# A change to a kernel

A Trainium2 kernel in raw Bass. Each change is traced through the code before it is run; then its result is given, and at the end why.

## The inputs

From the reference program:

~~~python
kernel_name = 'mk_adj_preln_d2_adj_r2_3a23d5'
_drawn_inputs = setup_inputs
def setup_inputs(seed: int=0):
    np.random.seed(seed)
    _w = jnp.asarray
    def _rec_inputs():
        import jax
        import jax.numpy as jnp
        _gk = jax.random.key(seed)
        x = -0.000929 + 1 * jax.random.normal(jax.random.fold_in(_gk, 1), (4096, 128), jnp.float32)
        _a = jax.random.bernoulli(jax.random.fold_in(_gk, 2), 0.00390625, (4096, 4096))
        _a = jnp.logical_or(_a, jnp.eye(4096, dtype=bool))
        _af = _a.astype(jnp.float32)
        adj = _af
        return (x, adj)
    x, adj = _rec_inputs()
    def _L0_gnn_setup():
        import jax, jax.numpy as jnp
        import numpy as np
        N, DIN, DOUT = (4096, 128, 128)
        NEG = -9000000000000000.0
        ALPHA = 0.2
        key = jax.random.key(seed)
        kx, ka, kw, ks, kr = jax.random.split(key, 5)
        X = jax.random.normal(kx, (N, DIN), dtype=jnp.float32)
        A = (jax.random.uniform(ka, (N, N)) < 0.01).astype(jnp.float32)
        A = A.at[jnp.arange(N), jnp.arange(N)].set(1.0)
        lim_w = float(np.sqrt(6.0 / (DIN + DOUT)))
        W = jax.random.uniform(kw, (DOUT, DIN), jnp.float32, -lim_w, lim_w)
        b = jnp.zeros((DOUT,), jnp.float32)
        lim_a = float(np.sqrt(6.0 / (DOUT + 1)))
        a_s = jax.random.uniform(ks, (DOUT, 1), jnp.float32, -lim_a, lim_a)
        a_r = jax.random.uniform(kr, (DOUT, 1), jnp.float32, -lim_a, lim_a)
        return {'X': X, 'A': A, 'W': W, 'b': b, 'a_s': a_s, 'a_r': a_r}
    _L0_gnn_all = _L0_gnn_setup()
    _L0_gnn_in = {k: v for k, v in _L0_gnn_all.items() if k in ('W', 'b', 'a_s', 'a_r')}
    del _L0_gnn_all
    def _L1_gnn_setup():
        import jax, jax.numpy as jnp
        import numpy as np
        N, D = (4096, 128)
        EDGE_PROB = 0.005
        COS_EPS = 1e-08
        key = jax.random.key(seed)
        kx, ka = jax.random.split(key)
        x = jax.random.normal(kx, (N, D), dtype=jnp.float32)
        adj = (jax.random.uniform(ka, (N, N)) < EDGE_PROB).astype(jnp.float32)
        return {'t': jnp.float32(0.0), 'x': x, 'adj': adj, 'alpha': jnp.float32(0.5), 'beta': jnp.float32(1.0)}
    _L1_gnn_all = _L1_gnn_setup()
    _L1_gnn_in = {k: v for k, v in _L1_gnn_all.items() if k in ('t', 'alpha', 'beta')}
    del _L1_gnn_all
    return {'x': x, 'adj': adj, 'L0_gnn_W': _L0_gnn_in['W'], 'L0_gnn_b': _L0_gnn_in['b'], 'L0_gnn_a_s': _L0_gnn_in['a_s'], 'L0_gnn_a_r': _L0_gnn_in['a_r'], 'L1_gnn_t': _L1_gnn_in['t'], 'L1_gnn_alpha': _L1_gnn_in['alpha'], 'L1_gnn_beta': _L1_gnn_in['beta']}
def setup_inputs(seed=0):
    import zlib
    import numpy as np
    out = dict(_drawn_inputs(seed))
    spreads = {'L0_gnn_b': (0.0, 0.1)}
    factors = {}
    for name, (base, spread) in spreads.items():
        noise = np.random.default_rng([zlib.crc32(name.encode()), seed]).standard_normal(out[name].shape)
        drawn = base * np.exp(spread * noise) if base else spread * noise
        out[name] = jnp.asarray(drawn.astype(out[name].dtype))
    for name, factor in factors.items():
        out[name] = (out[name] * factor).astype(out[name].dtype)
    return out
~~~

## The kernel

This version passes the check below.

~~~python
from contextlib import ExitStack
import concourse.bass as bass
from concourse import mybir
ALU = mybir.AluOpType
ACT = mybir.ActivationFunctionType
F32 = mybir.dt.float32
F16 = mybir.dt.float16
BF16 = mybir.dt.bfloat16
U8 = mybir.dt.uint8
U16 = mybir.dt.uint16
AX = mybir.AxisListType
P = 128
SLOPE = 0.2
LN_EPS = 1e-5
COS_EPS = 1e-8
HN_SCALE = 256.0
DH_SCALE = 1024.0
H_SCALE = 64.0
EDGE = 4.0
Y_SCALE = 16.0
def gat_then_cosine_diffusion(nc, x, adjT, WT, params, out):
    N, D = x.shape
    T = N // P
    CW = 1024
    C = N // CW
    R = CW // P
    HW = CW // 2
    RH = R // 2
    A = D + 1
    BK = 3
    NT = C * T
    SLOTS = 4
    ASLOTS = 4
    TP = T // 2
    assert D == P and N == C * CW
    assert T * EDGE < 256
    def bank(r):
        return r // BK, (r % BK) * A
    BANKS = [(k, min(BK, R - BK * k)) for k in range((R + BK - 1) // BK)]
    def wait(engine, semaphore, value):
        if not (isinstance(value, int) and value <= 0):
            engine.wait_ge(semaphore, value)
    with ExitStack() as ctx:
        def sb(name, shape, dt=F32):
            return ctx.enter_context(nc.sbuf_tensor(name, shape, dt))
        def sem(name):
            return ctx.enter_context(nc.semaphore(name))
        adj8 = sb("adj8", [P, NT, CW], U8)
        stage = sb("stage", [P, SLOTS, CW])
        cbuf = sb("cbuf", [P, T * A])
        gbuf = sb("gbuf", [P, T, A])
        res = sb("res", [P, T, D])
        wt = sb("wt", [P, 2, CW])
        degs = sb("degs", [P, 2, HW], U16)
        degb = sb("degb", [P, CW], BF16)
        ident = sb("ident", [P, P])
        ones = sb("ones", [1, P])
        ones16 = sb("ones16", [P, P], F16)
        onesb = sb("onesb", [P, 2], BF16)
        hcol = sb("hcol", [P, R], F16)
        bst = sb("bst", [P, R, 6])
        mv = sb("mv", [P, 2, R, 2])
        pow_in = sb("pow_in", [P, 3, T])
        rstd = sb("rstd", [P, T])
        dis = sb("dis", [P, T])
        invn = sb("invn", [P, T])
        half = sb("half", [P, T])
        nmr = sb("nmr", [P, T])
        ssq = sb("ssq", [P, T])
        disd = sb("disd", [P, T])
        vj = sb("vj", [P, T])
        gj = sb("gj", [P, T])
        rden = sb("rden", [P, R])
        sc = sb("sc", [P, 16])
        (C_RMAX, C_RTOP, C_M8R, C_M2R, C_MBS, C_BAS, C_EMA, C_SIG, C_MSIG,
         C_BSC, C_NB, C_E0, C_AS, C_T) = range(14)
        def col(k):
            return sc[:, k:k + 1]
        def row(ap, t):
            return ap[:, bass.ds(t, 1), :].squeeze(1)
        def flat(ap):
            return ap.rearrange("p a b -> p (a b)")
        SHIFT = 16
        cb = cbuf[:, SHIFT:SHIFT + N]
        h1 = cbuf[:, SHIFT:SHIFT + N].rearrange("p (t d) -> p t d", d=D)
        hp = cbuf[:, :].bitcast(F16)[:, 0:T * (2 * D + 1)].rearrange("p (t a) -> p t a", a=2 * D + 1)
        late = flat(adj8[:, NT - T:NT, :]).bitcast(F32)
        h0 = late[:, 0:T * D].rearrange("p (t d) -> p t d", d=D)
        h0T = late[:, T * D:2 * T * D]
        wk = flat(adj8[:, NT - T - 4:NT - T, :]).bitcast(F32)
        par_sb = wk[:, 0:4 * P + 4]
        w_sb, as_sb, bc_sb = wk[:, 0:P], wk[:, P:2 * P], wk[:, 2 * P:3 * P]
        ar_as = wk[:, 3 * P:3 * P + 2]
        alpha, beta = wk[:, 3 * P + 2:3 * P + 3], wk[:, 3 * P + 3:3 * P + 4]
        brow = wk[:, 3 * P + 4:4 * P + 5]
        wtr = wk[:, 4 * P + 8:4 * P + 8 + A]
        ws_sb = wk[:, 6 * P:7 * P]
        adj_pairs = flat(adj8[:, :, :]).bitcast(U16).rearrange("p (n i) -> p n i", i=HW)
        dh = flat(stage[:, :, :]).bitcast(F16).rearrange("p (t k d) -> p t k d", k=2, d=D)
        yp = flat(stage[:, 0:2, :]).bitcast(F16).rearrange("p (b k i) -> p b k i", b=2, k=2)
        fin = flat(stage[:, 2:4, :])[:, 0:R * A].rearrange("p (r a) -> p r a", a=A)
        hnT = flat(gbuf[:, :, :])[:, 0:N].bitcast(F16).rearrange("p (k i) -> p k i", k=2)
        hn = flat(degs[:, :, :]).bitcast(F32).rearrange("p (t d) -> p t d", d=D)
        tot = degb[:, :].bitcast(F32)[:, 0:A]
        a16 = wt[:, 0, :].bitcast(BF16).rearrange("p (s i) -> p s i", s=ASLOTS)
        hparts = wt[:, 1, :].bitcast(F16).rearrange("p (k t d) -> p k t d", k=2, d=D)
        ps = ctx.enter_context(nc.psum_tensor("ps", [P, 8, 512], F32))
        def area(k):
            return flat(ps[:, 2 * k:2 * k + 2, :])
        def first_bank(c):
            return 4 * (c % 2)
        def acc(fb, r, width):
            b, o = bank(r)
            return ps[:, fb + b, o:o + width]
        def accs(fb, k, n):
            return ps[:, fb + k, 0:n * A].rearrange("p (r a) -> p r a", a=A)
        x_loaded = [sem(f"x_loaded{q}") for q in range(C)]
        w_loaded = sem("w_loaded")
        stage_loaded = [sem(f"stage_loaded{s}") for s in range(SLOTS)]
        adj_kept = sem("adj_kept")
        consts_ready = sem("consts_ready")
        pow_asked = sem("pow_asked")
        pow_done = sem("pow_done")
        dve_step = sem("dve_step")
        wprod_ready = sem("wprod_ready")
        wprod_kept = sem("wprod_kept")
        nmr_ready = sem("nmr_ready")
        h0_ready = [sem(f"h0_ready{q}") for q in range(C)]
        h0T_psum = sem("h0T_psum")
        h0T_ready = sem("h0T_ready")
        H_psum = sem("H_psum")
        H_kept = sem("H_kept")
        s_psum = sem("s_psum")
        rmax_part = sem("rmax_part")
        rmax_row = sem("rmax_row")
        rmax_one = sem("rmax_one")
        rmax_all = sem("rmax_all")
        shift_ready = sem("shift_ready")
        vg_ready = sem("vg_ready")
        c_raw = sem("c_raw")
        scal_ready = sem("scal_ready")
        g_ready = sem("g_ready")
        c_ready = sem("c_ready")
        p_ready = sem("p_ready")
        p_used = sem("p_used")
        count_step = sem("count_step")
        degb_ready = sem("degb_ready")
        deg_psum = sem("deg_psum")
        acc_free = sem("acc_free")
        h1_ready = sem("h1_ready")
        ssq_ready = sem("ssq_ready")
        dh_hi = sem("dh_hi")
        dh_lo = sem("dh_lo")
        a16_dve = sem("a16_dve")
        a16_act = sem("a16_act")
        a16_used = sem("a16_used")
        d_free = [sem(f"d_free{k}") for k in range(2)]
        d_step = sem("d_step")
        hn_ready = sem("hn_ready")
        hnT_psum = sem("hnT_psum")
        hnT_hi = sem("hnT_hi")
        hnT_lo = sem("hnT_lo")
        hp_hi = sem("hp_hi")
        hp_ready = sem("hp_ready")
        tot_psum = sem("tot_psum")
        z_ready = sem("z_ready")
        q_ready = sem("q_ready")
        y_ready = sem("y_ready")
        yhi_ready = sem("yhi_ready")
        ylo_ready = sem("ylo_ready")
        y_used = sem("y_used")
        fin_step = sem("fin_step")
        out_ready = sem("out_ready")
        stored = sem("stored")
        xt = x.rearrange("(t p) d -> p t d", p=P)
        ot = out.rearrange("(t p) d -> p t d", p=P)
        at = adjT.rearrange("(t p) (c i) -> c t p i", p=P, i=CW)
        POW_LN0 = [q + 1 for q in range(C)]
        def POW_DIS(c):
            return C + 2 * c + 1
        def POW_LN1(c):
            return C + 2 * c + 2
        POW_NORM = 3 * C + 1
        block = ctx.enter_context(nc.Block())
        @block.sync
        def _(sp):
            sp.dma_start(par_sb, params).then_inc(w_loaded, 16)
            sp.dma_start(wtr[:, 0:D], WT).then_inc(w_loaded, 16)
            for q in range(C):
                sp.dma_start(res[:, q * R:(q + 1) * R, :], xt[:, q * R:(q + 1) * R, :]).then_inc(x_loaded[q], 16)
            def load(c, g, first):
                for s in range(SLOTS):
                    if not first:
                        sp.wait_ge(adj_kept, c * T + g * SLOTS + s - (SLOTS - 1))
                    sp.dma_start(stage[:, s, :], at[c, g * SLOTS + s]).then_inc(stage_loaded[s], 16)
            load(0, 0, True)
            with sp.Fori(1, T // SLOTS) as g:
                load(0, g, False)
            with sp.Fori(1, C) as c:
                with sp.Fori(0, T // SLOTS) as g:
                    load(c, g, False)
            for c in range(C):
                sp.wait_ge(out_ready, c + 1)
                sp.dma_start(ot[:, c * R:(c + 1) * R, :], res[:, c * R:(c + 1) * R, :]).then_inc(stored, 16)
            sp.wait_ge(stored, 16 * C)
        @block.gpsimd
        def _(pool):
            pool.memset(ident[:, :], 0.0).then_inc(consts_ready, 1)
            pool.memset(half[:, :], -0.5).then_inc(consts_ready, 1)
            pool.memset(ones[:, :], 1.0).then_inc(consts_ready, 1)
            pool.memset(ones16[:, :], 1.0).then_inc(consts_ready, 1)
            pool.memset(onesb[:, :], 1.0).then_inc(consts_ready, 1)
            pool.memset(hcol[:, :], H_SCALE).then_inc(consts_ready, 1)
            pool.wait_ge(consts_ready, 6)
            pool.affine_select(out=ident[:, :], in_=ident[:, :], compare_op=ALU.not_equal, fill=1.0, base=0,
                               pattern=[[-1, P]], channel_multiplier=1).then_inc(consts_ready, 1)
            chunk_cols = [slice(q * R, (q + 1) * R) for q in range(C)]
            asks = [(rstd, 0, w) for w in chunk_cols]
            for w in chunk_cols:
                asks += [(dis, 1, w), (rstd, 0, w)]
            asks.append((invn, 2, slice(0, T)))
            for k, (dst, src, w) in enumerate(asks):
                pool.wait_ge(pow_asked, k + 1)
                nc.gpsimd.tensor_tensor(dst[:, w], pow_in[:, src, w], half[:, w], ALU.pow).then_inc(pow_done, 1)
        @block.scalar
        def _(act):
            def normalize(dst, t):
                return nc.scalar.activation(dst, res[:, t, :], ACT.Relu, bias=nmr[:, t:t + 1], scale=rstd[:, t:t + 1])
            act.wait_ge(wprod_ready, 1)
            nc.scalar.activation(wtr[:, D:A], ps[:, 7, 128:129], ACT.Copy).then_inc(wprod_kept, 1)
            nc.scalar.activation(brow[:, D:A], ps[:, 7, 130:131], ACT.Copy).then_inc(wprod_kept, 1)
            nc.scalar.activation(col(C_BAS), ps[:, 7, 131:132], ACT.Copy).then_inc(wprod_kept, 1)
            nc.scalar.activation(ws_sb, ps[:, 7, 0:P], ACT.Copy).then_inc(wprod_kept, 1)
            nc.scalar.activation(col(C_EMA), alpha, ACT.Exp, scale=-1.0).then_inc(scal_ready, 1)
            for q in range(C):
                act.wait_ge(h0T_psum, q + 1)
                nc.scalar.activation(h0T[:, q * CW:(q + 1) * CW], area(q % 2), ACT.Copy).then_inc(h0T_ready, 1)
                if q % 2 == 0:
                    act.wait_ge(nmr_ready, q // 2 + 1)
                    for t in range(R):
                        ins = normalize(h0[:, (q + 1) * R + t, :], (q + 1) * R + t)
                    ins.then_inc(h0_ready[q + 1], 1)
            act.wait_ge(shift_ready, 1)
            nc.scalar.activation(gj[:, :], gbuf[:, :, D], ACT.Exp, bias=col(C_M2R), scale=SLOPE).then_inc(vg_ready, 1)
            nc.scalar.activation(vj[:, :], gbuf[:, :, D], ACT.Exp, bias=col(C_M8R), scale=1 - SLOPE).then_inc(vg_ready, 1)
            def c_exp(q):
                act.wait_ge(s_psum, q + 1)
                nc.scalar.activation(cb[:, q * CW:(q + 1) * CW], area(0 if q == 0 else 2), ACT.Exp, bias=col(C_MBS),
                                     scale=-(1 - SLOPE)).then_inc(c_raw, 1)
            def keep(g):
                for s in range(SLOTS):
                    act.wait_ge(stage_loaded[s], 16 * g + 16)
                    nc.scalar.activation(adj8[:, g * SLOTS + s, :], stage[:, s, :], ACT.Copy,
                                         scale=EDGE).then_inc(adj_kept, 1)
            GC = T // SLOTS
            c_exp(0)
            nc.scalar.activation(col(C_E0), col(C_NB), ACT.Exp).then_inc(scal_ready, 1)
            for q in range(1, C):
                keep(2 * q - 2)
                keep(2 * q - 1)
                c_exp(q)
            def norm1(c):
                act.wait_ge(nmr_ready, C // 2 + 1 + c)
                for t in range(c * R, (c + 1) * R):
                    ins = normalize(h1[:, t, :], t)
                ins.then_inc(h1_ready, 1)
            AHEAD = 5
            with act.Fori(2 * C - 2, GC + AHEAD) as g:
                keep(g)
            act.wait_ge(g_ready, C)
            act.wait_ge(c_ready, C)
            for c in range(C - 1):
                norm1(c)
                with act.Fori((c + 1) * GC + AHEAD, min((c + 2) * GC + AHEAD, C * GC)) as g:
                    keep(g)
            def dis_h(q):
                act.wait_ge(pow_done, POW_DIS(q))
                for t in range(q * R, (q + 1) * R):
                    ins = nc.scalar.activation(dh[:, t, 0, :], h1[:, t, :], ACT.Copy, scale=dis[:, t:t + 1])
                ins.then_inc(dh_hi, 1)
            def squares(q):
                act.wait_ge(h1_ready, q + 1)
                if q >= 1:
                    act.wait_ge(ssq_ready, q)
                for t in range(R):
                    ins = nc.scalar.activation(area(1)[:, t * D:(t + 1) * D], h1[:, q * R + t, :], ACT.Square,
                                               accum_out=ssq[:, q * R + t:q * R + t + 1])
                ins.then_inc(ssq_ready, 1)
            act.wait_ge(adj_kept, NT)
            for q in range(C - 1):
                dis_h(q)
            act.wait_ge(acc_free, C - 1)
            for q in range(C - 1):
                squares(q)
            def widen(c, hf, g):
                for s in range(ASLOTS // 2, ASLOTS):
                    k = (2 * c + hf) * T + g * ASLOTS + s
                    wait(act, a16_used, k - (ASLOTS - 1))
                    nc.scalar.activation(a16[:, s, :], adj8[:, c * T + g * ASLOTS + s, hf * HW:(hf + 1) * HW],
                                         ACT.Copy).then_inc(a16_act, 1)
            def make_hn(c, hf):
                for t in range(RH):
                    tile = c * R + hf * RH + t
                    ins = nc.scalar.activation(hn[:, t, :], row(h1, tile), ACT.Copy, scale=invn[:, bass.ds(tile, 1)])
                ins.then_inc(hn_ready, 1)
            def hnT_high(sub, hf):
                act.wait_ge(hnT_psum, sub)
                w = bass.ds((sub - 1) * HW, HW)
                nc.scalar.activation(hnT[:, 0, w], ps[:, 4 + hf, :], ACT.Copy).then_inc(hnT_hi, 1)
            def beside_diffusion(c, hf):
                sub = 2 * c + hf
                first = isinstance(c, int) and sub == 0
                widen(c, hf, 0)
                if first:
                    widen(c, hf, 1)
                    norm1(C - 1)
                    act.wait_ge(h1_ready, C)
                    dis_h(C - 1)
                    squares(C - 1)
                else:
                    hnT_high(sub, 1 - hf)
                    widen(c, hf, 1)
                    make_hn(c, hf)
                if hf == 1:
                    nc.scalar.activation(hparts[:, 0, :, :], h1[:, bass.ds(c * R, R), :], ACT.Copy,
                                         scale=H_SCALE).then_inc(hp_hi, 1)
                for g in range(2, GC):
                    widen(c, hf, g)
                    if first and g == 5:
                        act.wait_ge(pow_done, POW_NORM)
                        act.wait_ge(degb_ready, C)
                        make_hn(c, hf)
            act.wait_ge(p_used, NT)
            beside_diffusion(0, 0)
            beside_diffusion(0, 1)
            with act.Fori(1, C) as c:
                beside_diffusion(c, 0)
                beside_diffusion(c, 1)
            hnT_high(2 * C, 1)
            def expo(n, par):
                act.wait_ge(z_ready, n + 1)
                nc.scalar.activation(area(par), area(par), ACT.Exp, bias=col(C_NB),
                                     scale=col(C_BSC)).then_inc(q_ready, 1)
            def y_high(n, par):
                act.wait_ge(y_ready, n + 1)
                wait(act, y_used, n - 1)
                nc.scalar.activation(yp[:, par, 0, :], wt[:, par, :], ACT.Copy,
                                     scale=Y_SCALE).then_inc(yhi_ready, 1)
            act.wait_ge(a16_used, 2 * NT)
            expo(0, 0)
            expo(1, 1)
            y_high(0, 0)
            expo(2, 0)
            y_high(1, 1)
            with act.Fori(1, NT // 2 - 1) as k:
                expo(2 * k + 1, 1)
                y_high(2 * k, 0)
                expo(2 * k + 2, 0)
                y_high(2 * k + 1, 1)
            expo(NT - 1, 1)
            y_high(NT - 2, 0)
            y_high(NT - 1, 1)
        @block.tensor
        def _(pe):
            pe.wait_ge(w_loaded, 16 * 2)
            pe.matmul(ps[:, 7, 0:P], w_sb, as_sb, start=True, stop=True)
            pe.matmul(ps[:, 7, 128:129], w_sb, ar_as[:, 0:1], start=True, stop=True)
            pe.matmul(ps[:, 7, 130:132], bc_sb, ar_as, start=True, stop=True).then_inc(wprod_ready, 1)
            pe.wait_ge(consts_ready, 7)
            def turn_h0(q):
                pe.wait_ge(h0_ready[q], 1)
                if q >= 2:
                    pe.wait_ge(h0T_ready, q - 1)
                for t in range(R):
                    mm = pe.transpose(area(q % 2)[:, t * P:(t + 1) * P], h0[:, q * R + t, :], ident[:, :])
                mm.then_inc(h0T_psum, 1)
            turn_h0(0)
            for q in range(C):
                if q + 1 < C:
                    turn_h0(q + 1)
                pe.wait_ge(h0T_ready, q + 1)
                if q == 0:
                    pe.wait_ge(wprod_kept, 4)
                if q >= 1:
                    pe.wait_ge(H_kept, q)
                for t in range(R):
                    mm = pe.matmul(acc(4, t, A), h0T[:, (q * R + t) * P:(q * R + t + 1) * P], wtr,
                                   start=True, stop=True)
                mm.then_inc(H_psum, 1)
            def scores(q):
                for f in range(CW // 512):
                    mm = pe.matmul(ps[:, (0 if q == 0 else 4) + f, :], ws_sb,
                                   h0T[:, q * CW + f * 512:q * CW + (f + 1) * 512], start=True, stop=True)
                mm.then_inc(s_psum, 1)
            scores(0)
            pe.wait_ge(rmax_part, 1)
            pe.transpose(ps[0:1, 7, 256:256 + P], col(C_RMAX), ident[:, :]).then_inc(rmax_row, 1)
            pe.wait_ge(rmax_one, 1)
            pe.matmul(ps[:, 7, 400:401], ones[:, :], sc[0:1, C_RTOP:C_RTOP + 1],
                      start=True, stop=True).then_inc(rmax_all, 1)
            def attend(c, k, first=False):
                fb = first_bank(c)
                for par in range(2):
                    n = c * T + 2 * k + par
                    pe.wait_ge(p_ready, n + 1)
                    for r in range(R):
                        mm = pe.matmul(acc(fb, r, A), wt[:, par, r * P:(r + 1) * P], gbuf[:, 2 * k + par, :],
                                       start=first and par == 0 and r % BK == 0, stop=False, skip_group_check=True)
                    mm.then_inc(p_used, 1)
            def degrees(c):
                pe.wait_ge(degb_ready, c + 1)
                for r in range(R):
                    mm = pe.matmul(ps[:, first_bank(c) + 3, r:r + 1], degb[:, r * P:(r + 1) * P], onesb[:, 0:1],
                                   start=r == 0, stop=r == R - 1, skip_group_check=True)
                mm.then_inc(deg_psum, 1)
            for c in range(C):
                if c >= 2:
                    pe.wait_ge(acc_free, c - 1)
                attend(c, 0, True)
                if c == 0:
                    for q in range(1, C):
                        if q >= 2:
                            pe.wait_ge(c_raw, q)
                        scores(q)
                        pe.wait_ge(g_ready, q + 1)
                        attend(c, q)
                    rest = C
                else:
                    attend(c, 1)
                    degrees(c - 1)
                    rest = 2
                with pe.Fori(rest // 2, TP // 2) as kk:
                    attend(c, 2 * kk)
                    attend(c, 2 * kk + 1)
            degrees(C - 1)
            def diffuse(c, hf, t):
                k = (2 * c + hf) * (T // 2) + (t // ASLOTS) * (ASLOTS // 2) + t % (ASLOTS // 2) + 1
                pe.wait_ge(a16_dve if t % ASLOTS < ASLOTS // 2 else a16_act, k)
                if t % R == 0:
                    pe.wait_ge(dh_lo, t // R + 1)
                for r in range(RH):
                    mm = pe.matmul(ps[:, 2 * hf + r // 2, (r % 2) * 2 * D:(r % 2 + 1) * 2 * D],
                                   a16[:, t % ASLOTS, r * P:(r + 1) * P], dh[:, t, :, :].rearrange("p k d -> p (k d)"),
                                   start=t == 0 and r % 2 == 0, stop=t == T - 1, skip_group_check=True)
                mm.then_inc(a16_used, 1)
            def diffuse_half(c, hf):
                pe.wait_ge(d_free[hf], c + 1)
                for t in range(T - ASLOTS):
                    diffuse(c, hf, t)
                pe.wait_ge(hn_ready, 2 * c + hf + 1)
                for t in range(RH):
                    mm = pe.transpose(ps[:, 4 + hf, t * P:(t + 1) * P], hn[:, t, :], ident[:, :])
                mm.then_inc(hnT_psum, 1)
                for t in range(T - ASLOTS, T):
                    diffuse(c, hf, t)
            with pe.Fori(0, C) as c:
                diffuse_half(c, 0)
                pe.wait_ge(ssq_ready, C)
                diffuse_half(c, 1)
            def cosine(c, t, n, par):
                wait(pe, y_ready, n - 1)
                if isinstance(n, int) and n < 2:
                    pe.wait_ge(d_free[par], C + 1)
                for a, b in ((0, 0), (0, 1), (1, 0)):
                    for f in range(CW // 512):
                        mm = pe.matmul(ps[:, 2 * par + f, :], hnT[:, a, bass.ds(t * P, P)],
                                       hnT[:, b, bass.ds(c * CW + f * 512, 512)],
                                       start=(a, b) == (0, 0), stop=a == 1, skip_group_check=True)
                mm.then_inc(z_ready, 1)
            def weigh(t, n, par, first=False):
                pe.wait_ge(ylo_ready, n + 1)
                for r in range(R):
                    hi, lo = (yp[:, par, k, r * P:(r + 1) * P] for k in range(2))
                    pe.matmul(acc(4, r, A), hi, hp[:, t, 0:A], start=first and r % BK == 0, stop=False,
                              skip_group_check=True)
                    pe.matmul(acc(4, r, D), hi, hp[:, t, A:A + D], start=False, stop=False, skip_group_check=True)
                    mm = pe.matmul(acc(4, r, A), lo, hp[:, t, 0:A], start=False, stop=False, skip_group_check=True)
                mm.then_inc(y_used, 1)
            cosine(0, 0, 0, 0)
            cosine(0, 1, 1, 1)
            pe.wait_ge(hnT_lo, 2 * C)
            pe.wait_ge(hp_ready, C)
            for t in range(T):
                pe.matmul(ps[:, 7, 0:A], ones16[:, :], hp[:, t, 0:A], start=(t == 0), stop=False, skip_group_check=True)
                mm = pe.matmul(ps[:, 7, 0:D], ones16[:, :], hp[:, t, A:A + D], start=False, stop=(t == T - 1),
                               skip_group_check=True)
            mm.then_inc(tot_psum, 1)
            cosine(0, 2, 2, 0)
            AHEAD = 3
            for c in range(C):
                for t in range(4):
                    n = c * T + t
                    cosine(c, t + AHEAD, n + AHEAD, (t + AHEAD) % 2)
                    if t == 0 and c >= 1:
                        pe.wait_ge(acc_free, C + c)
                    weigh(t, n, t % 2, t == 0)
                with pe.Fori(1, T // 4 - 1) as g:
                    for s in range(4):
                        cosine(c, 4 * g + s + AHEAD, c * T + 4 * g + s + AHEAD, (s + AHEAD) % 2)
                        weigh(4 * g + s, c * T + 4 * g + s, s % 2)
                for t in range(T - 4, T):
                    n = c * T + t
                    if t + AHEAD < T:
                        cosine(c, t + AHEAD, n + AHEAD, (t + AHEAD) % 2)
                    elif c + 1 < C:
                        cosine(c + 1, t + AHEAD - T, n + AHEAD, (t + AHEAD) % 2)
                    weigh(t, n, t % 2)
        @block.vector
        def _(dve):
            class Chain:
                def __init__(self, semaphore, base=0):
                    self.semaphore, self.base, self.k = semaphore, base, 0
                def link(self, ins):
                    self.k += 1
                    ins.then_inc(self.semaphore, 1)
                    dve.wait_ge(self.semaphore, self.base + self.k)
            pro = Chain(dve_step)
            def statistics(c, m=0):
                for t in range(R):
                    ins = nc.vector.bn_stats(bst[:, t, :], res[:, c * R + t, :])
                pro.link(ins)
                for t in range(R):
                    ins = nc.vector.bn_aggr(mv[:, m, t, :], bst[:, t, :])
                pro.link(ins)
                nc.vector.tensor_scalar(pow_in[:, 0, c * R:(c + 1) * R], mv[:, m, :, 1], LN_EPS, None,
                                        ALU.add).then_inc(pow_asked, 1)
            def mean_shift(c, answer, m=0):
                dve.wait_ge(pow_done, answer)
                w = slice(c * R, (c + 1) * R)
                nc.vector.scalar_tensor_tensor(out=nmr[:, w], in0=mv[:, m, :, 0], scalar=-1.0, in1=rstd[:, w],
                                               op0=ALU.mult, op1=ALU.mult).then_inc(nmr_ready, 1)
            def center(q, m):
                w = slice(q * R, (q + 1) * R)
                pro.link(nc.vector.tensor_tensor(h0[:, w, :], res[:, w, :],
                                                 mv[:, m, :, 0:1].broadcast_to([P, R, D]), ALU.subtract))
            def norm0(q):
                dve.wait_ge(pow_done, POW_LN0[q])
                w = slice(q * R, (q + 1) * R)
                nc.vector.scalar_tensor_tensor(
                    out=h0[:, w, :], in0=h0[:, w, :], scalar=0.0, in1=rstd[:, w].unsqueeze(2).broadcast_to([P, R, D]),
                    op0=ALU.max, op1=ALU.mult).then_inc(h0_ready[q], 1)
            def keep_H(q):
                dve.wait_ge(H_psum, q + 1)
                for k, n in BANKS:
                    t0 = q * R + k * BK
                    ins = nc.vector.tensor_tensor(gbuf[:, t0:t0 + n, :], accs(4, k, n),
                                                  brow.unsqueeze(1).broadcast_to([P, n, A]), ALU.add)
                ins.then_inc(H_kept, 1)
            dve.wait_ge(x_loaded[0], 16)
            statistics(0, 0)
            center(0, 0)
            norm0(0)
            dve.wait_ge(x_loaded[1], 16)
            statistics(1, 1)
            dve.wait_ge(x_loaded[2], 16)
            statistics(2, 0)
            mean_shift(1, POW_LN0[1], 1)
            center(2, 0)
            norm0(2)
            dve.wait_ge(x_loaded[3], 16)
            statistics(3, 1)
            dve.wait_ge(scal_ready, 1)
            pro.link(nc.vector.tensor_scalar(col(C_T), col(C_EMA), 1.0, None, ALU.add))
            pro.link(nc.vector.reciprocal(col(C_SIG), col(C_T)))
            nc.vector.tensor_scalar(col(C_MSIG), col(C_SIG), -1.0, -1.0, ALU.mult, ALU.add)
            nc.vector.tensor_scalar(col(C_BSC), beta, 1.0 / HN_SCALE ** 2, None, ALU.mult)
            nc.vector.scalar_tensor_tensor(out=col(C_NB), in0=beta, scalar=-1.0, in1=beta, op0=ALU.mult, op1=ALU.min)
            mean_shift(3, POW_LN0[3], 1)
            dve.wait_ge(wprod_kept, 4)
            pro.link(nc.vector.tensor_scalar(col(C_AS), col(C_BAS), -(1 - SLOPE), None, ALU.mult))
            for q in range(C):
                keep_H(q)
            dve.wait_ge(H_kept, C)
            nc.vector.tensor_reduce(col(C_RMAX), gbuf[:, :, D], AX.X, ALU.max).then_inc(rmax_part, 1)
            dve.wait_ge(rmax_row, 1)
            nc.vector.tensor_reduce(sc[0:1, C_RTOP:C_RTOP + 1], ps[0:1, 7, 256:256 + P], AX.X,
                                    ALU.max).then_inc(rmax_one, 1)
            dve.wait_ge(rmax_all, 1)
            nc.vector.tensor_scalar(col(C_M2R), ps[:, 7, 400:401], -SLOPE, None, ALU.mult)
            pro.link(nc.vector.tensor_scalar(col(C_M8R), ps[:, 7, 400:401], -(1 - SLOPE), None, ALU.mult))
            nc.vector.tensor_tensor(col(C_MBS), col(C_AS), col(C_M8R), ALU.add).then_inc(shift_ready, 1)
            def scale_H(q):
                w = slice(q * R, (q + 1) * R)
                nc.vector.tensor_tensor(gbuf[:, w, 0:D], gbuf[:, w, 0:D],
                                        gj[:, w].unsqueeze(2).broadcast_to([P, R, D]), ALU.mult)
                nc.vector.tensor_copy(gbuf[:, w, D], gj[:, w]).then_inc(g_ready, 1)
            def cap_c(q):
                dve.wait_ge(c_raw, q + 1)
                w = slice(q * CW, (q + 1) * CW)
                nc.vector.tensor_scalar(cb[:, w], cb[:, w], 1.0, None, ALU.min).then_inc(c_ready, 1)
            def edge_weights(c, t, par, first=False):
                n = c * T + t
                dve.wait_ge(adj_kept, n + 1)
                if not first:
                    dve.wait_ge(p_used, n - 1)
                nc.vector.scalar_tensor_tensor(out=wt[:, par, :], in0=cb[:, c * CW:(c + 1) * CW],
                                               scalar=vj[:, bass.ds(t, 1)], in1=adj8[:, n, :],
                                               op0=ALU.max, op1=ALU.mult).then_inc(p_ready, 1)
            def count_edges(c, k):
                m = c * TP + k
                if isinstance(k, int) and k == 0:
                    return
                if isinstance(k, int) and k == 1:
                    wait(dve, degb_ready, c)
                    before = adj_pairs[:, 2 * m - 2:2 * m, :]
                else:
                    dve.wait_ge(count_step, m - 1)
                    before = degs[:, :, :]
                nc.vector.tensor_tensor(degs[:, :, :], before, adj_pairs[:, bass.ds(2 * m, 2), :],
                                        ALU.add).then_inc(count_step, 1)
            def sum_counts(c):
                dve.wait_ge(count_step, (c + 1) * TP - 1)
                wait(dve, deg_psum, c)
                even, odd = (degs[:, k, :].bitcast(U8) for k in range(2))
                nc.vector.tensor_tensor(degb[:, :], even, odd, ALU.add).then_inc(degb_ready, 1)
                dve.sem_inc(count_step, 1)
            def edge_pair(c, k, first=False):
                edge_weights(c, 2 * k, 0, first)
                edge_weights(c, 2 * k + 1, 1, first)
                count_edges(c, k)
            def ask_dis(c):
                dve.wait_ge(deg_psum, c + 1)
                nc.vector.tensor_scalar(pow_in[:, 1, c * R:(c + 1) * R], ps[:, first_bank(c) + 3, 0:R], EDGE,
                                        1.0 / (EDGE * DH_SCALE ** 2), ALU.max, ALU.mult).then_inc(pow_asked, 1)
            def add_attention(c):
                fb = first_bank(c)
                dve.wait_ge(p_used, (c + 1) * T)
                for k, n in BANKS:
                    ins = nc.vector.reciprocal(rden[:, k * BK:k * BK + n], accs(fb, k, n)[:, :, D])
                pro.link(ins)
                for r in range(R):
                    dst = res[:, c * R + r, :]
                    ins = nc.vector.scalar_tensor_tensor(out=dst, in0=acc(fb, r, D), scalar=rden[:, r:r + 1],
                                                         in1=dst, op0=ALU.mult, op1=ALU.add)
                ins.then_inc(acc_free, 1)
            def x1_statistics(c):
                dve.wait_ge(acc_free, c + 1)
                statistics(c)
            dve.wait_ge(vg_ready, 2)
            scale_H(0)
            cap_c(0)
            dve.wait_ge(c_ready, 1)
            edge_weights(0, 0, 0, True)
            edge_weights(0, 1, 1, True)
            scale_H(1)
            scale_H(2)
            edge_pair(0, 1)
            cap_c(1)
            scale_H(3)
            edge_pair(0, 2)
            cap_c(2)
            edge_pair(0, 3)
            cap_c(3)
            with dve.Fori(2, TP // 2) as kk:
                edge_pair(0, 2 * kk)
                edge_pair(0, 2 * kk + 1)
            sum_counts(0)
            dve.wait_ge(c_ready, C)
            for c in range(1, C):
                edge_pair(c, 0)
                add_attention(c - 1)
                edge_pair(c, 1)
                edge_pair(c, 2)
                ask_dis(c - 1)
                x1_statistics(c - 1)
                edge_pair(c, 3)
                mean_shift(c - 1, POW_LN1(c - 1))
                with dve.Fori(2, TP // 2) as kk:
                    edge_pair(c, 2 * kk)
                    edge_pair(c, 2 * kk + 1)
                sum_counts(c)
            def dis_h_low(q):
                dve.wait_ge(dh_hi, q + 1)
                for t in range(q * R, (q + 1) * R):
                    ins = nc.vector.scalar_tensor_tensor(out=dh[:, t, 1, :], in0=h1[:, t, :], scalar=dis[:, t:t + 1],
                                                         in1=dh[:, t, 0, :], op0=ALU.mult, op1=ALU.subtract)
                ins.then_inc(dh_lo, 1)
            def widen(c, hf, g):
                for s in range(ASLOTS // 2):
                    k = (2 * c + hf) * T + g * ASLOTS + s
                    wait(dve, a16_used, k - (ASLOTS - 1))
                    nc.vector.tensor_copy(a16[:, s, :],
                                          adj8[:, c * T + g * ASLOTS + s, hf * HW:(hf + 1) * HW]).then_inc(a16_dve, 1)
            def take_diffusion(chain, c, hf, part):
                dve.wait_ge(a16_used, (2 * c + hf + 1) * T)
                for r in range(RH):
                    tile = c * R + hf * RH + r
                    o = (r % 2) * 2 * D + part * D
                    ins = nc.vector.scalar_tensor_tensor(
                        out=row(res, tile), in0=ps[:, 2 * hf + r // 2, o:o + D], scalar=disd[:, bass.ds(tile, 1)],
                        in1=row(res, tile), op0=ALU.mult, op1=ALU.add)
                if part:
                    chain.link(ins)
                else:
                    ins.then_inc(d_free[hf], 1)
            def hnT_low(sub, hf):
                dve.wait_ge(hnT_hi, sub)
                w = bass.ds((sub - 1) * HW, HW)
                nc.vector.tensor_tensor(hnT[:, 1, w], ps[:, 4 + hf, :], hnT[:, 0, w], ALU.subtract).then_inc(hnT_lo, 1)
            def drop_h1(chain, c):
                w = bass.ds(c * R, R)
                chain.link(nc.vector.scalar_tensor_tensor(out=res[:, w, :], in0=h1[:, w, :], scalar=col(C_MSIG),
                                                          in1=res[:, w, :], op0=ALU.mult, op1=ALU.add))
            def split_h1(chain, c):
                w = bass.ds(c * R, R)
                dve.wait_ge(hp_hi, c + 1)
                chain.link(nc.vector.scalar_tensor_tensor(out=hparts[:, 1, :, :], in0=h1[:, w, :], scalar=H_SCALE,
                                                          in1=hparts[:, 0, :, :], op0=ALU.mult, op1=ALU.subtract))
            def place_hp(c):
                w = bass.ds(c * R, R)
                nc.vector.tensor_copy(hp[:, w, D], hcol[:, :])
                nc.vector.tensor_copy(hp[:, w, 0:D], hparts[:, 0, :, :])
                nc.vector.tensor_copy(hp[:, w, A:A + D], hparts[:, 1, :, :]).then_inc(hp_ready, 1)
            def beside_diffusion(chain, c, hf):
                sub = 2 * c + hf
                for g in range(T // ASLOTS):
                    widen(c, hf, g)
                    if g == 1:
                        hnT_low(sub, 1 - hf)
                        take_diffusion(chain, c - 1 + hf, 1 - hf, 1)
                    if g == 2:
                        take_diffusion(chain, c - 1 + hf, 1 - hf, 0)
                    if g == 3 and hf == 0:
                        drop_h1(chain, c)
                    if g == 3 and hf == 1:
                        split_h1(chain, c)
                    if g == 4 and hf == 1:
                        place_hp(c)
            nc.vector.tensor_scalar(disd[:, 0:TP], dis[:, 0:TP], 1.0 / (EDGE * DH_SCALE ** 2), None,
                                    ALU.mult).then_inc(d_free[0], 1)
            dis_h_low(0)
            dve.wait_ge(p_used, NT)
            widen(0, 0, 0)
            add_attention(C - 1)
            ask_dis(C - 1)
            x1_statistics(C - 1)
            dis_h_low(1)
            mean_shift(C - 1, POW_LN1(C - 1))
            nc.vector.tensor_scalar(disd[:, TP:T], dis[:, TP:T], 1.0 / (EDGE * DH_SCALE ** 2), None,
                                    ALU.mult).then_inc(d_free[1], 1)
            widen(0, 0, 1)
            dis_h_low(2)
            widen(0, 0, 2)
            widen(0, 0, 3)
            drop_h1(pro, 0)
            widen(0, 0, 4)
            dve.wait_ge(ssq_ready, C)
            nc.vector.tensor_scalar(pow_in[:, 2, :], ssq[:, :], COS_EPS ** 2, 1.0 / HN_SCALE ** 2,
                                    ALU.max, ALU.mult).then_inc(pow_asked, 1)
            widen(0, 0, 5)
            dis_h_low(C - 1)
            widen(0, 0, 6)
            widen(0, 0, 7)
            beside_diffusion(pro, 0, 1)
            with dve.Fori(1, C) as c:
                chain = Chain(d_step, (c - 1) * 4)
                beside_diffusion(chain, c, 0)
                beside_diffusion(chain, c, 1)
            hnT_low(2 * C, 1)
            take_diffusion(pro, C - 1, 1, 1)
            take_diffusion(pro, C - 1, 1, 0)
            def mask(n, par):
                dve.wait_ge(q_ready, n + 1)
                wait(dve, ylo_ready, n - 1)
                nc.vector.scalar_tensor_tensor(out=wt[:, par, :], in0=area(par), scalar=col(C_E0),
                                               in1=adj8[:, n, :], op0=ALU.subtract, op1=ALU.mult).then_inc(y_ready, 1)
            def y_low(n, par):
                dve.wait_ge(yhi_ready, n + 1)
                nc.vector.scalar_tensor_tensor(out=yp[:, par, 1, :], in0=wt[:, par, :], scalar=Y_SCALE,
                                               in1=yp[:, par, 0, :], op0=ALU.mult,
                                               op1=ALU.subtract).then_inc(ylo_ready, 1)
            def take_sums(c):
                dve.wait_ge(y_used, (c + 1) * T)
                if c >= 1:
                    dve.wait_ge(out_ready, c)
                for k, n in BANKS:
                    ins = nc.vector.tensor_tensor(fin[:, k * BK:k * BK + n, :], accs(4, k, n),
                                                  tot[:, :].unsqueeze(1).broadcast_to([P, n, A]), ALU.add)
                ins.then_inc(acc_free, 1)
            def finish(c):
                dve.wait_ge(acc_free, C + 1 + c)
                pro.link(nc.vector.reciprocal(rden[:, :], fin[:, :, D]))
                pro.link(nc.vector.tensor_scalar(rden[:, :], rden[:, :], col(C_SIG), None, ALU.mult))
                for r in range(R):
                    dst = res[:, c * R + r, :]
                    ins = nc.vector.scalar_tensor_tensor(out=dst, in0=fin[:, r, 0:D], scalar=rden[:, r:r + 1],
                                                         in1=dst, op0=ALU.mult, op1=ALU.add)
                ins.then_inc(out_ready, 1)
            def mask_pair(k):
                mask(2 * k + 1, 1)
                y_low(2 * k, 0)
                mask(2 * k + 2, 0)
                y_low(2 * k + 1, 1)
            dve.wait_ge(scal_ready, 2)
            mask(0, 0)
            mask_pair(0)
            dve.wait_ge(tot_psum, 1)
            nc.vector.tensor_scalar(tot[:, :], ps[:, 7, 0:A], col(C_E0), EDGE * Y_SCALE, ALU.mult, ALU.mult)
            mask_pair(1)
            for c in range(C):
                if c >= 1:
                    mask_pair(c * TP)
                    mask_pair(c * TP + 1)
                with dve.Fori(c * TP + 2, c * TP + 4) as k:
                    mask_pair(k)
                if c >= 1:
                    finish(c - 1)
                with dve.Fori(c * TP + 4, (c + 1) * TP - (c == C - 1)) as k:
                    mask_pair(k)
                if c == C - 1:
                    mask(NT - 1, 1)
                    y_low(NT - 2, 0)
                    y_low(NT - 1, 1)
                take_sums(c)
            for hf in range(2):
                dve.wait_ge(d_free[hf], C + 1)
            finish(C - 1)
def kernel(**inputs):
    import numpy as _np
    import concourse.bacc as _bacc
    from concourse import mybir as _mybir
    from concourse.bass_utils import run_bass_kernel_spmd as _run
    x = _np.ascontiguousarray(inputs["x"])
    n = x.shape[1]
    b = _np.asarray(inputs["L0_gnn_b"])
    W = _np.asarray(inputs["L0_gnn_W"])
    a_s = _np.asarray(inputs["L0_gnn_a_s"])
    columns = [W, _np.broadcast_to(a_s, (n, n)), _np.broadcast_to(b[:, None], (n, n)),
               _np.asarray(inputs["L0_gnn_a_r"]), a_s,
               _np.broadcast_to(_np.asarray(inputs["L1_gnn_alpha"]), (n, 1)),
               _np.broadcast_to(_np.asarray(inputs["L1_gnn_beta"]), (n, 1)),
               _np.broadcast_to(b[None, :], (n, n))]
    arrays = {"x": x, "adjT": _np.asarray(inputs["adj"]).T, "WT": W.T, "params": _np.concatenate(columns, axis=1)}
    arrays = {k: _np.ascontiguousarray(v) for k, v in arrays.items()}
    nc = _bacc.Bacc("TRN2", target_bir_lowering=False, num_devices=1)
    args = [nc.dram_tensor(k, v.shape, _mybir.dt.from_np(v.dtype), kind="ExternalInput").ap()
            for k, v in arrays.items()]
    args.append(nc.dram_tensor("out", x.shape, _mybir.dt.from_np(x.dtype), kind="ExternalOutput").ap())
    gat_then_cosine_diffusion(nc, *args)
    r = _run(nc, [arrays], core_ids=[0])
    return r.results[0]["out"]
~~~

## The check

Each version is built for the chip and then run in the instruction-level simulator with its race detector on. The run must end, and the outputs must be finite and agree with the reference within bounds. A version can fail by a data race, a semaphore race, a deadlock, NaN or inf, wrong values, a read of memory that it has not written, or a refusal by the build. The simulator fills memory that was never written with NaN and refuses most reads of bytes that still belong to an earlier tile. The race detector takes semaphore waits and drains, with what follows from them, as order. Queue order serves between TensorE's matmuls and transposes, except in the row-tile case below; on another engine it does not order a compute instruction's write after an earlier compute instruction's read, whatever the distance. It also counts as data races, when nothing orders them, two engines on one PSUM bank and 32-partition quadrant, reads included; two matmuls from different row tiles of one tiling mode into one bank and quadrant; and two Pool instructions in which different Q7 cores both read or both write the same 16 partitions, the cores being counted from each operand's start partition. A wait on an engine's compute instruction covers its earlier compute instructions. Most reads of SBUF or PSUM bytes last written under another tensor's name are refused, padding included.

## Change 1, to the kernel above

~~~diff
--- before.py
+++ after.py
@@ -240,6 +240,12 @@
                     for t in range(R):
                         ins = normalize(h0[:, (q + 1) * R + t, :], (q + 1) * R + t)
                     ins.then_inc(h0_ready[q + 1], 1)
+            def keep(g):
+                for s in range(SLOTS):
+                    act.wait_ge(stage_loaded[s], 16 * g + 16)
+                    nc.scalar.activation(adj8[:, g * SLOTS + s, :], stage[:, s, :], ACT.Copy,
+                                         scale=EDGE).then_inc(adj_kept, 1)
+            keep(0)
             act.wait_ge(shift_ready, 1)
             nc.scalar.activation(gj[:, :], gbuf[:, :, D], ACT.Exp, bias=col(C_M2R), scale=SLOPE).then_inc(vg_ready, 1)
             nc.scalar.activation(vj[:, :], gbuf[:, :, D], ACT.Exp, bias=col(C_M8R), scale=1 - SLOPE).then_inc(vg_ready, 1)
@@ -247,17 +253,12 @@
                 act.wait_ge(s_psum, q + 1)
                 nc.scalar.activation(cb[:, q * CW:(q + 1) * CW], area(0 if q == 0 else 2), ACT.Exp, bias=col(C_MBS),
                                      scale=-(1 - SLOPE)).then_inc(c_raw, 1)
-            def keep(g):
-                for s in range(SLOTS):
-                    act.wait_ge(stage_loaded[s], 16 * g + 16)
-                    nc.scalar.activation(adj8[:, g * SLOTS + s, :], stage[:, s, :], ACT.Copy,
-                                         scale=EDGE).then_inc(adj_kept, 1)
             GC = T // SLOTS
             c_exp(0)
             nc.scalar.activation(col(C_E0), col(C_NB), ACT.Exp).then_inc(scal_ready, 1)
             for q in range(1, C):
-                keep(2 * q - 2)
-                keep(2 * q - 1)
+                with act.Fori((1, 2, 6)[q - 1], (2, 6, 9)[q - 1]) as g:
+                    keep(g)
                 c_exp(q)
             def norm1(c):
                 act.wait_ge(nmr_ready, C // 2 + 1 + c)
@@ -265,7 +266,7 @@
                     ins = normalize(h1[:, t, :], t)
                 ins.then_inc(h1_ready, 1)
             AHEAD = 5
-            with act.Fori(2 * C - 2, GC + AHEAD) as g:
+            with act.Fori(9, GC + AHEAD) as g:
                 keep(g)
             act.wait_ge(g_ready, C)
             act.wait_ge(c_ready, C)
@@ -414,17 +415,23 @@
                                    start=r == 0, stop=r == R - 1, skip_group_check=True)
                 mm.then_inc(deg_psum, 1)
             for c in range(C):
+                if c == 1:
+                    pe.wait_ge(c_raw, C)
                 if c >= 2:
                     pe.wait_ge(acc_free, c - 1)
                 attend(c, 0, True)
                 if c == 0:
+                    scores(1)
                     for q in range(1, C):
-                        if q >= 2:
-                            pe.wait_ge(c_raw, q)
-                        scores(q)
                         pe.wait_ge(g_ready, q + 1)
                         attend(c, q)
-                    rest = C
+                    for q in range(2, C):
+                        with pe.Fori(2 * (q - 1), 2 * q) as kk:
+                            attend(c, 2 * kk)
+                            attend(c, 2 * kk + 1)
+                        pe.wait_ge(c_raw, q)
+                        scores(q)
+                    rest = 4 * (C - 1)
                 else:
                     attend(c, 1)
                     degrees(c - 1)
@@ -548,24 +555,24 @@
                 ins.then_inc(H_kept, 1)
             dve.wait_ge(x_loaded[0], 16)
             statistics(0, 0)
+            dve.wait_ge(x_loaded[1], 16)
+            statistics(1, 1)
             center(0, 0)
             norm0(0)
-            dve.wait_ge(x_loaded[1], 16)
-            statistics(1, 1)
+            mean_shift(1, POW_LN0[1], 1)
             dve.wait_ge(x_loaded[2], 16)
             statistics(2, 0)
-            mean_shift(1, POW_LN0[1], 1)
+            dve.wait_ge(x_loaded[3], 16)
+            statistics(3, 1)
             center(2, 0)
             norm0(2)
-            dve.wait_ge(x_loaded[3], 16)
-            statistics(3, 1)
+            mean_shift(3, POW_LN0[3], 1)
             dve.wait_ge(scal_ready, 1)
             pro.link(nc.vector.tensor_scalar(col(C_T), col(C_EMA), 1.0, None, ALU.add))
             pro.link(nc.vector.reciprocal(col(C_SIG), col(C_T)))
             nc.vector.tensor_scalar(col(C_MSIG), col(C_SIG), -1.0, -1.0, ALU.mult, ALU.add)
             nc.vector.tensor_scalar(col(C_BSC), beta, 1.0 / HN_SCALE ** 2, None, ALU.mult)
             nc.vector.scalar_tensor_tensor(out=col(C_NB), in0=beta, scalar=-1.0, in1=beta, op0=ALU.mult, op1=ALU.min)
-            mean_shift(3, POW_LN0[3], 1)
             dve.wait_ge(wprod_kept, 4)
             pro.link(nc.vector.tensor_scalar(col(C_AS), col(C_BAS), -(1 - SLOPE), None, ALU.mult))
             for q in range(C):
@@ -645,18 +652,16 @@
             scale_H(1)
             scale_H(2)
             edge_pair(0, 1)
-            cap_c(1)
             scale_H(3)
             edge_pair(0, 2)
-            cap_c(2)
             edge_pair(0, 3)
-            cap_c(3)
             with dve.Fori(2, TP // 2) as kk:
                 edge_pair(0, 2 * kk)
                 edge_pair(0, 2 * kk + 1)
             sum_counts(0)
-            dve.wait_ge(c_ready, C)
             for c in range(1, C):
+                cap_c(c)
+                dve.wait_ge(c_ready, c + 1)
                 edge_pair(c, 0)
                 add_attention(c - 1)
                 edge_pair(c, 1)
~~~

### Trace

1. The hunks in order, with T=32, C=4, R=8, GC=8, TP=16, NT=128.
 - ACT: `keep` is defined earlier, and `keep(0)` now runs before `act.wait_ge(shift_ready, 1)`. It touches stage 0..3, adj8 tiles 0..3, `stage_loaded` and `adj_kept`.
 - ACT: the keeps between the `c_exp` calls become Fori ranges 1..2, 2..6 and 6..9.
 - ACT: the later loop starts at 9 instead of 6.
 - PE: `scores(2)` and `scores(3)` move behind more attends of chunk 0, `rest` becomes 12, and a `c_raw` wait is added at c=1. Banks 4, 5 and 0..2.
 - DVE prologue: statistics, center, norm0 and mean_shift are reordered. mv, bst, nmr, `pow_asked`, `dve_step`.
 - DVE main: `cap_c(1..3)` leave chunk 0, and the wait `c_ready, C` goes. Each chunk c now begins with `cap_c(c)` and a wait for c+1.

2. Does the early `keep(0)` overwrite aliased data? `late` is adj8 tiles 96..127 and `wk` is 92..95. Tiles 0..3 lie outside both. `keep(0)` waits for stage_loaded[s] ≥ 16, which SP's `load(0, 0, True)` raises with no dependence on ACT. SP's reload of slot s in group 1 waits for `adj_kept` ≥ s+1, which is raised by the read of that slot. This hunk is safe.

3. Is every group kept once? The sequence is 0; then 1; 2,3,4,5; 6,7,8; then `act.Fori(9, GC + AHEAD)` = 9..12. The norm1 loops take 13..20, 21..28 and 29..31. All 32 groups appear once, in order. After group 12, `adj_kept` stands at 52.

4. PE for chunk 0: attend(0,0), scores(1), attend 1, 2, 3. For q=2, kk is 2 and 3, so attend 4..7, then wait c_raw ≥ 2 and scores(2). For q=3, kk is 4 and 5, so attend 8..11, then c_raw ≥ 3 and scores(3). The rest is Fori(6, 8), attend 12..15. All 16 pairs are covered.
 Can this block against ACT? c_exp(1) needs only scores(1), behind tiles 0 and 1, and group 0 is kept. scores(2) needs tiles up to 15, and ACT has kept 24 before c_exp(2). scores(3) needs tiles up to 23, and ACT has kept 36 before c_exp(3). No cycle arises here.

5. PSUM banks: scores(1..3) write banks 4 and 5, and attend for c=0 accumulates in 0..2. c_exp reads area(2), banks 4 and 5. Each overwrite follows `pe.wait_ge(c_raw, q)`. At c=1 attend starts bank 4 with start=True, and the new `pe.wait_ge(c_raw, C)` puts it after the last ACT read. That added wait is satisfiable, since c_exp(3) sits before ACT's later loops.

6. DVE prologue: statistics(1,1) now precedes center(0,0), but it writes mv slot 1 while center reads slot 0. bst is rewritten only after the linked bn_aggr. statistics(2,0) rewrites mv slot 0 after the linked center(0,0). statistics(3,1) rewrites slot 1, read by mean_shift(1). The links of statistics(2) come after that mean_shift and cover it. `pow_asked` still rises in the order 0, 1, 2, 3, so POW_LN0 holds. mean_shift(1) raises nmr_ready to 1 and mean_shift(3) to 2, as ACT expects. C_NB is written before shift_ready, which ACT waits for before computing C_E0. The reordering is clean.

7. Is cb capped before use? Chunk 0 reads cb columns 0..1023, capped by cap_c(0) with c_ready ≥ 1. Chunk c reads its own columns after cap_c(c) and `dve.wait_ge(c_ready, c + 1)`. The data dependence is covered.

8. Who else waits on `c_ready`? ACT retains, unchanged after the loop to group 12:
 `act.wait_ge(g_ready, C)`
 `act.wait_ge(c_ready, C)`
 The first is met, since scale_H(0..3) all come early in DVE's chunk 0. The second needs four increments. When does the fourth come now? `c_ready` is incremented only by cap_c: cap_c(0) gives 1, cap_c(1) at c=1 gives 2, cap_c(2) at c=2 gives 3, and cap_c(3) at c=3 gives 4. The fourth therefore lies behind all of DVE's chunks 1 and 2 in program order.

9. Can DVE get there while ACT is held? Chunk 0 needs `adj_kept` up to 32, and 52 is reached. At c=1, edge_weights(1, t) waits for `adj_kept` ≥ 33+t. t=19 gives n=51 and a wait for 52, which passes. t=20 gives n=52 and `dve.wait_ge(adj_kept, n + 1)` = 53. Only ACT's `keep` increments `adj_kept`, and group 13 lies in the Fori after norm1(0), behind the wait for c_ready ≥ 4.
 In detail, t=20 is pair k=10, so kk=5 of `dve.Fori(2, TP // 2)`. `c_ready` is 2 at that time.

10. Might another wait free the loop? mean_shift(0) for LN1 comes before kk=2 and only raises nmr_ready, which norm1(0) would use after the blocked c_ready wait. SP refills stage slots for group 13 and then waits for `adj_kept` to rise. PE waits for p_ready 53. Pool waits for further pow_asked. None of them raises c_ready or adj_kept. The cycle is closed: ACT needs c_ready 4 from DVE, and DVE needs adj_kept 53 from ACT. In the earlier order all four caps were in chunk 0, where 32 kept tiles suffice, so no such dependence existed.

11. Weighing: the ACT/DVE cycle depends on program order alone and occurs on every schedule. No race or uninitialised read was found in the work before it, and the Fori bounds are plain constants. The forecast is that the run stops in chunk 1, with DVE waiting for the 53rd kept tile and ACT for the fourth capped chunk: a deadlock.

Verdict before the run: it deadlocks (chance of passing: 2 in 100).

### Result

The version deadlocked.

~~~text
DeadlockException: Deadlock detected!
simulate(): machine quiescent with 12 timeline(s) still parked — deadlock:
  Core 0: ACT waits for DVE, DVE waits for ACT.
  The program has branches, so an instruction said to be still to come may never run.
  Core 0: ACT is stuck at I-420 (EventSemaphore, just before kernel.py:228): c_ready (Sem135) is 2 and must be >= 4. DVE I-4994 (TensorScalarPtr, kernel.py:597) would add 1, but comes 25 instructions after I-4897, where DVE is stuck; 1 more instruction would add to it.
  Core 0: DVE is stuck at I-4897 (RegisterAlu, just before kernel.py:603): adj_kept (Sem109) is 52 and must be >= 53. ACT I-445 (Activation, kernel.py:246) would add 1, but comes 13 instructions after I-420, where ACT is stuck; 11 more instructions would add to it.
  Core 0: SP is stuck at I-6448 (FusedRegOps, just before kernel.py:195): adj_kep
~~~

## Trying a fix

Steps 8 to 10 found this: ACT's I-420 holds `c_ready` at 2 against `act.wait_ge(c_ready, C)`, and DVE's I-4897 holds `adj_kept` at 52 against 53. Moving `cap_c` set it off. `norm1(c)` needs only chunk c released, which its `nmr_ready` wait supplies.

~~~diff
--- before.py
+++ after.py
@@ -270,5 +270,4 @@
                 keep(g)
             act.wait_ge(g_ready, C)
-            act.wait_ge(c_ready, C)
             for c in range(C - 1):
                 norm1(c)
~~~

`h1` tiles of chunk c cover exactly the `cb` columns of chunk c. `mean_shift(c)` follows that chunk's cap and edge weights on DVE, so `nmr_ready` orders the overwrite. `norm1(0)` needs DVE only through tile 39, below the 52 kept; `norm1(1)` and `norm1(2)` need 71 and 103, against 84 and 116. The risk is a later fault that the deadlock hid, but the score banks and the late aliases of `adj8` check out. Chance of passing: 90 in 100.

The patched version passed the check.

The run confirms that ending the cycle is enough for this check and that no second fault showed behind it; the patched version was not run on a chip. The patch cures the fault: the deleted wait ordered nothing that the `nmr_ready` wait in `norm1(c)` does not order, so neither an order nor a part of change 1 is given up. A wait for `c_ready` of c + 1 inside `norm1` would also have done, redundantly.

## Why change 1 failed

The deciding rule comes from the code: each engine runs its own waits in program order, so a wait for a full count must not hold back what the counting engine still needs. Before the change all four caps stood in chunk 0, whose 32 tiles lie within the 52 kept. A chip would hang too, since the Trainium skill's hang page names unsatisfiable semaphore waits as a cause (not run).

The trace in hindsight. Steps 8 and 9 decided it, with step 10's closed cycle; their counts hold.

Step 5 is false in "Each overwrite follows `pe.wait_ge(c_raw, q)`": `scores(1)` overwrites the H products in banks 4 and 5 with no `c_raw` wait. What orders it is PE's `rmax_part` wait, which DVE raises after waiting for `H_kept` ≥ C, and the later `p_ready` wait in `attend(0, 0)` covers it too; of the scores only `scores(2)` and `scores(3)` have the `c_raw` wait. The step also leaves out that `c_exp(0)` reads `area(0)`, banks 0 and 1, which `attend(0, 0)` overwrites with no `c_raw` wait of its own; its `p_ready` wait orders that, because `cap_c(0)` waits for `c_raw` before the first edge weights.

The patched version keeps every edit of change 1, to which the deleted wait did not belong, and passed, which supports the trace's finding that they bring no race in the simulator.

To carry over. When an edit spreads a semaphore's increments over later loop trips, find every remaining wait for its full count on other engines, and check what the incrementing engine needs from behind that wait before the last increment.
